# A change to a kernel

A Trainium2 kernel in Tile. Each change is traced through the code before it is run; then its result is given, and at the end why.

## The inputs

From the reference program:

~~~python
kernel_name = 'mk_conv_seq_d2_conv_nchw64_a5f704'
~~~

The reference program's inputs, by name, type and shape:

~~~text
x: float32 [8, 64, 64, 64]
L0_conv_wq: float32 [64, 64]
L0_conv_bq: float32 [64]
L0_conv_wk: float32 [64, 64]
L0_conv_bk: float32 [64]
L0_conv_wv: float32 [64, 64]
L0_conv_bv: float32 [64]
L1_conv_move1: float32 [1, 64, 1, 1]
L1_conv_w1: float32 [64, 64, 1, 1]
L1_conv_cb1: float32 [64]
L1_conv_gamma1: float32 [64]
L1_conv_beta1: float32 [64]
L1_conv_rm1: float32 [64]
L1_conv_rv1: float32 [64]
L1_conv_move3: float32 [1, 64, 1, 1]
L1_conv_w3: float32 [64, 64, 3, 3]
L1_conv_cb3: float32 [64]
L1_conv_gamma3: float32 [64]
L1_conv_beta3: float32 [64]
L1_conv_rm3: float32 [64]
L1_conv_rv3: float32 [64]
L1_conv_move5: float32 [1, 64, 1, 1]
L1_conv_w5: float32 [64, 64, 5, 5]
L1_conv_cb5: float32 [64]
L1_conv_gamma5: float32 [64]
L1_conv_beta5: float32 [64]
L1_conv_rm5: float32 [64]
L1_conv_rv5: float32 [64]
L1_conv_gw: float32 [64, 16]
L1_conv_gb: float32 [64]
~~~

## The kernel

This version passes the check below. Parts that the changes do not touch are left out, as marked.

~~~python
from contextlib import ExitStack
import concourse.bass as bass
import concourse.tile as tile
from concourse import mybir
from concourse._compat import with_exitstack
from concourse.masks import make_identity
F32 = mybir.dt.float32
BF16 = mybir.dt.bfloat16
I32 = mybir.dt.int32
AF = mybir.ActivationFunctionType
ALU = mybir.AluOpType
AX = mybir.AxisListType
PSUM = bass.MemoryType.PSUM
P = 128
C = 64
HH = 64
N = HH * HH
KS = (1, 3, 5)
QB = 512
NQ = N // QB
NK = N // P
ROWS = QB // HH
SPLIT = [slice(0, 224), slice(224, QB)]
H = C
# ... lines 25 to 28 left out
PARTS = ((slice(0, 384), 1), (slice(384, QB), 4))
LOW, HIGH = 1e-20, 1e20
@with_exitstack
def conv_seq_kernel(ctx, tc, x, wqv, wk, wv, w1, w3, w5, wtap, gw, out):
# ... lines 33 to 35 left out
    of = out.rearrange("b c h w -> (b c) (h w)")
    img = [slice(0, C), slice(C, P)]
    cp = ctx.enter_context(tc.tile_pool(name="const", bufs=1))
# ... lines 39 to 41 left out
    fp = ctx.enter_context(tc.tile_pool(name="fp", bufs=1))
    sm = ctx.enter_context(tc.tile_pool(name="small", bufs=2))
    dp = ctx.enter_context(tc.tile_pool(name="dram", bufs=2, space=bass.MemoryType.DRAM))
    ps_s = ctx.enter_context(tc.tile_pool(name="ps_s", bufs=2, space=PSUM))
    ps_a = ctx.enter_context(tc.tile_pool(name="ps_a", bufs=1, space=PSUM))
    ps_m = ctx.enter_context(tc.tile_pool(name="ps_m", bufs=2, space=PSUM))
    def m_tile(name):
        return ps_m.tile([P, QB], F32, tag="m", name=name)
    def x_tile(name):
        return xp.tile([P, N], F32, tag="x", name=f"x_{name}")
    def load_x(name, rows, queues=(nc.sync,)):
        xt = x_tile(name)
        for c in range(4):
            cols = bass.ts(c, N // 4)
# ... lines 56 to 82 left out
    ones = cp.tile([P, P], F32, tag="ones", name="ones")
    nc.vector.memset(ones, 1.0)
    ident = cp.tile([P, P], F32, tag="ident", name="ident")
    make_identity(nc, ident)
# ... lines 87 to 112 left out
    bv2 = cp.tile([P, 1], F32, tag="bv2", name="bv2")
    ngb = cp.tile([P, 1], F32, tag="ngb", name="ngb")
    inv = cp.tile([P, 3], F32, tag="inv", name="inv")
    def warm(n):
        t = m_tile("warm")
        for _ in range(n):
            nc.tensor.matmul(t[:, 0:P], ones, ones, start=True, stop=True)
    def projection():
        t = m_tile("mm_p")
        nc.tensor.matmul(t[:, 0:P], wq_s, wk_s, start=True, stop=True)
        nc.vector.tensor_copy(mm, t[:, 0:P])
    def key_bias():
        t = m_tile("kb_p")
        nc.tensor.matmul(t[:, 0:1], wk_s, bq_s, start=True, stop=True)
        nc.vector.tensor_copy(kb, t[:, 0:1])
    def vectors():
        nc.vector.tensor_scalar(inv, rv, BN_EPS, None, ALU.add)
        nc.vector.tensor_scalar(bv2, bv_s, 2.0, None, ALU.mult)
        nc.vector.tensor_scalar(ngb, gb_s, -1.0, None, ALU.mult)
        nc.scalar.activation(inv, inv, AF.Sqrt)
        nc.scalar.activation(lim[:, 2:3], ones[:, 0:1], AF.Exp)
    sf = cp.tile([P, 3], F32, tag="sf", name="sf")
    nm = cp.tile([P, 3], F32, tag="nm", name="nm")
    def weight_mean(n):
        one = slice(n, n + 1)
        nc.vector.tensor_reduce(nm[:, one], w_all[:, taps[n]], AX.X, ALU.add, negate=True)
        nc.vector.tensor_scalar(nm[:, one], nm[:, one], 1.0 / (C * KS[n] ** 2), None, ALU.mult)
    def weight_scale(n):
        one = slice(n, n + 1)
        nc.vector.tensor_reduce(
            sf[:, one], w_all[:, taps[n]], AX.X, ALU.add, apply_absolute_value=True
        )
        nc.vector.tensor_scalar(sf[:, one], sf[:, one], 1.0 / (C * KS[n] ** 2), None, ALU.mult)
# ... lines 146 to 149 left out
    def norms():
        nc.vector.reciprocal(inv, inv)
        nc.vector.tensor_tensor(inv, inv, gamma, ALU.mult)
        nc.vector.tensor_tensor(scale, inv, sf, ALU.mult)
        for i, (n, f) in enumerate(((1, 1 / 24), (2, 1 / 360), (2, 1 / 45))):
            nc.vector.tensor_scalar(frac[:, i : i + 1], scale[:, n : n + 1], f, None, ALU.mult)
        nc.vector.tensor_tensor(sh3, cb, rm, ALU.subtract)
        nc.vector.tensor_tensor(sh3, sh3, inv, ALU.mult)
        nc.vector.tensor_tensor(sh3, sh3, beta, ALU.add)
        nc.vector.tensor_reduce(shift, sh3, AX.X, ALU.add)
    diag = cp.tile([C, 3, C], F32, tag="diag", name="diag")
    nmb = cp.tile([P, 3, C], F32, tag="nmb", name="nmb")
    def mean_rows():
        for n in range(3):
            nc.vector.tensor_scalar(diag[:, n, :], ident[0:C, 0:C], nm[0:C, n : n + 1], None, ALU.mult)
    def mean_rows_out():
        pm = m_tile("nmb_p")
        nc.tensor.matmul(
            pm[:, 0 : 3 * C], ones[0:C, :], diag.rearrange("p n c -> p (n c)"), start=True, stop=True
        )
        nc.vector.tensor_copy(nmb, pm[:, 0 : 3 * C].rearrange("p (n c) -> p n c", c=C))
# ... lines 171 to 180 left out
        at = FIRST[k // 2] + k * r
        return wt[:, at : at + k, :].rearrange("p k c -> p (k c)")
    def weight_combinations(k):
# ... lines 184 to 186 left out
        def ones_():
# ... lines 188 to 193 left out
            if k == 5:
                ts(w[:, 0:2, :], w[:, 0:2, :], 5.0, None, ALU.mult)
        def twos(i, g):
            stt(e, g[k - 1], 4.0, g[k - 3], ALU.mult, ALU.add)
            if k == 5:
                stt(e, e, 4.0, g[0], ALU.mult, ALU.add)
                stt(o, g[3], 4.0, g[1], ALU.mult, ALU.add)
            for f in (2.0, -2.0):
                stt(w[:, i, :], o if k == 5 else g[1], f, e, ALU.mult, ALU.add)
                i += 1
        def ends():
            ts(e, g[0], 15.0 if k == 5 else 1.0, None, ALU.mult)
            ts(o, g[k - 1], -15.0 if k == 5 else 4.0, None, ALU.mult)
        steps = [ones_, lambda: twos(2, g)]
        if k == 5:
            steps.append(lambda: twos(4, g[::-1]))
        return steps + [ends]
    class Pair:
        def __init__(self, name, xt):
            self.name, self.x = name, xt
            self.xs = sm.tile([P, 8], F32, tag="xs", name=f"xs_{name}")
            self.q, self.x2, self.s, self.y1, self.acc, self.o = {}, {}, {}, {}, {}, {}
            self.sides = []
            self.es, self.r, self.joint, self.sc, self.gap, self.t = {}, {}, None, None, None, None
        def tile(self, pool, tag, i, shape=(P, QB), dtype=F32):
            return pool.tile(list(shape), dtype, tag=tag, name=f"{tag}_{self.name}_{i}")
        def mean_part(self, c, cols, scalar=False):
            if scalar:
                junk = sm.tile([P, N // 4], BF16, tag="cl", name=f"mean_{self.name}_{c}")
                nc.scalar.activation(
                    junk[:, 0 : cols.stop - cols.start],
                    self.x[:, cols],
                    AF.Identity,
                    accum_out=self.xs[:, c : c + 1],
                )
            else:
                nc.vector.tensor_reduce(self.xs[:, c : c + 1], self.x[:, cols], AX.X, ALU.add)
        def mean_sum(self, parts=4):
            self.xm = self.tile(sm, "xm", 0, (P, 1))
            nc.vector.tensor_reduce(self.xm, self.xs[:, 0:parts], AX.X, ALU.add)
        def mean_scores(self):
            self.pm = m_tile(f"pm_{self.name}")
            for b in range(2):
                nc.tensor.matmul(
                    self.pm[img[b], 0:1], mm[img[b], img[b]], self.xm[img[b]], start=True, stop=True
                )
# ... lines 240 to 245 stand in the diff
            self.v = self.tile(xp, "v", 0, (P, NK, P))
            wx = self.wx = self.tile(sm, "wx", 0, (P, C + 2))
            for b in range(2):
                nc.vector.tensor_copy(wx[img[b], 0:C], wv_s[img[b], img[b]])
# ... lines 250 to 255 stand in the diff
            nc.vector.tensor_copy(q[img[0]], self.pq[0][img[0]])
            nc.scalar.copy(q[img[1]], self.pq[1][img[1]])
        def early_values(self):
            pv = self.pv = acc_banks(f"pv_{self.name}_e")
            for i in range(4):
                for h in range(2):
                    for b in range(2):
                        nc.tensor.matmul(
                            pv[b][img[h], i * C : (i + 1) * C],
                            self.x[img[b], bass.ds(i * P + h * H, H)],
                            self.wx[img[b], 0:C],
                            start=True,
                            stop=True,
                        )
        def early_values_out(self):
            for b in range(2):
# ... lines 272 to 294 stand in the diff
            for b in range(2):
                nc.scalar.activation(
                    e[:, b, :], ps[:, b, :], AF.Exp, scale=1.0 / 8.0, bias=self.add[:, b, j, 1:2]
                )
            return e
        def early_unary(self):
            self.eu = self.tile(sm, "eu", 0, (P, 2, NK))
            nc.scalar.activation(self.eu[:, :, 0:4], self.add[:, :, :, 0], AF.Exp)
        def mean_to_queries(self, qb):
            q = self.q[qb]
            nc.vector.tensor_scalar(q, q, self.mx, None, ALU.subtract)
        def values(self, g, unary=True):
            pv = ps_s.tile([P, 2, QB], F32, tag="s", name=f"pv_{self.name}_{g}")
            w = C + 1
            for i in range(4):
                for h in range(2):
                    for b in range(2):
                        nc.tensor.matmul(
                            pv[img[h], b, i * w : (i + 1) * w],
                            self.x[img[b], bass.ds((4 * g + i) * P + h * H, H)],
                            self.wx[img[b], 0:w],
                            start=True,
                            stop=True,
                        )
            pvv = pv[:, :, 0 : 4 * w].rearrange("p b (t c) -> p b t c", c=w)
            nc.scalar.copy(
                self.v[:, 4 * g : 4 * g + 4, :].rearrange("p t (b c) -> p b t c", b=2),
                pvv[:, :, :, 0:C],
            )
            if unary:
                if g == 0:
                    self.eu = self.tile(sm, "eu", 0, (P, 2, NK))
                nc.scalar.activation(
                    self.eu[:, :, 4 * g : 4 * g + 4], pvv[:, :, :, C], AF.Exp
                )
        def unary_part(self, g):
            t = self.tile(sm, "cl", g)
            tv = t.rearrange("p (t b c) -> p b t c", b=2, c=C)
            nc.vector.tensor_tensor(
                tv,
                self.v[:, 4 * g : 4 * g + 4, :].rearrange("p t (b c) -> p b t c", b=2),
                self.eu[:, :, 4 * g : 4 * g + 4].unsqueeze(3).broadcast_to([P, 2, 4, C]),
                ALU.mult,
            )
            if g == 0:
                self.vu = t
            else:
                if g == 1:
                    old, self.vu = self.vu, self.tile(fp, "vu", 0)
                else:
                    old = self.vu
                nc.vector.tensor_tensor(self.vu, old, t, ALU.add)
        def unary_sum(self):
            for w in (2 * P, P):
# ... lines 349 to 369 stand in the diff
            for b in range(2):
                nc.vector.tensor_scalar(wu[img[b], img[b]], ones[img[b], 0:C], u[img[b]], None, ALU.mult)
            us = self.tile(sm, "us", 0, (P, NQ))
            ux = self.tile(sm, "ux", 0, (P, NQ))
            um = self.tile(sm, "um", 0, (P, NQ))
            def logits(nb, again):
                pu = m_tile(f"pu_{self.name}_{nb}_{again}")
                nc.tensor.matmul(pu, wu, self.x[:, bass.ts(nb, QB)], start=True, stop=True)
                return pu
            for nb in range(NQ):
                nc.vector.tensor_reduce(um[:, nb : nb + 1], logits(nb, 0), AX.X, ALU.max)
            top = self.tile(sm, "top", 0, (P, 1))
            nc.vector.tensor_reduce(top, um, AX.X, ALU.max, negate=True)
            for nb in range(NQ):
                one = slice(nb, nb + 1)
                eu = self.tile(sm, "cl", f"e{nb}")
                nc.scalar.activation(eu, logits(nb, 1), AF.Exp, bias=top, accum_out=us[:, one])
                nc.vector.scalar_tensor_tensor(
                    eu, eu, 1.0, self.x[:, bass.ts(nb, QB)], ALU.mult, ALU.mult, accum_out=ux[:, one]
                )
            su = self.tile(sm, "su", 1, (P, 1))
            xu = self.tile(sm, "xu", 0, (P, 1))
            nc.vector.tensor_reduce(su, us, AX.X, ALU.add)
            nc.vector.tensor_reduce(xu, ux, AX.X, ALU.add)
            nc.vector.reciprocal(su, su)
            nc.vector.tensor_tensor(xu, xu, su, ALU.mult)
            po = m_tile(f"pw_{self.name}")
            nc.tensor.matmul(po[:, 0:1], wv_s, xu, start=True, stop=True)
            self.ou = self.tile(sm, "ou", 0, (P, 1))
            nc.vector.tensor_tensor(self.ou, po[:, 0:1], bv2, ALU.add)
        def check(self, r, i, sides=(0, 1)):
            w = r.shape[-1]
            for side in sides:
                if w <= 8:
                    junk = self.tile(sm, "ck", f"{i}_{side}", (P, 8), BF16)
                else:
                    junk = self.tile(fp, "rc", f"ck_{i}_{side}", dtype=BF16)
                nc.scalar.activation(
                    junk[:, 0:w],
                    r,
                    AF.Sign,
                    bias=lim[:, side : side + 1],
                    scale=1.0 - 2.0 * side,
                    accum_out=fit[:, side, i : i + 1],
                )
        def query_tiles(self, qb, two=None):
            self.pq = (two or misc_banks)(f"pq_{self.name}_{qb}")
        def queries(self, qb, b):
            nc.tensor.matmul(
                self.pq[b][img[b], :],
                mm[img[b], img[b]],
                self.x[img[b], bass.ts(qb, QB)],
# ... lines 422 to 424 left out
        def queries_out(self, qb):
            q = self.q[qb] = self.tile(sm, "q", qb)
            nc.vector.tensor_scalar(q[img[0]], self.pq[0][img[0]], self.mx[img[0]], None, ALU.subtract)
            nc.scalar.activation(q[img[1]], self.pq[1][img[1]], AF.Identity, bias=self.nmx[img[1]])
# ... lines 429 to 436 left out
        def split_queries(self, qb, b, h):
            c = SPLIT[h]
            w = c.stop - c.start
            data = self.x[img[b], bass.ts(qb, QB)][:, c] if h == b else self.xc[img[h], 0:w]
            nc.tensor.matmul(
                self.pq[h][img[b], 0:w], mm[img[h], img[h]], data, start=True, stop=True
            )
        def split_queries_out(self, qb):
            q = self.q[qb] = self.tile(sm, "q", qb)
            data = [self.pq[h][:, 0 : c.stop - c.start] for h, c in enumerate(SPLIT)]
            nc.vector.tensor_scalar(q[:, SPLIT[0]], data[0], self.mx, None, ALU.subtract)
            nc.scalar.activation(q[:, SPLIT[1]], data[1], AF.Identity, bias=self.nmx)
        def scores(self, qb, j, neg=None, part=(slice(0, QB), 1), exp=True):
            cols, n = part
            w = cols.stop - cols.start
            name = f"{self.name}_{qb}_{cols.start}_{j}"
            ps = ps_s.tile([P, 2, QB], F32, tag="s", name=f"ps_{name}")
            for i in range(n):
                for h in range(2):
                    for b in range(2):
                        nc.tensor.matmul(
                            ps[img[h], b, i * w : (i + 1) * w],
                            self.x[img[b], bass.ds((n * j + i) * P + h * H, H)],
                            self.q[qb][img[b], cols],
                            start=True,
                            stop=neg is None,
                        )
            if not exp:
                return ps
            if neg is not None:
                for b in range(2):
                    nc.tensor.matmul(ps[:, b, :], ones[img[b], :], neg[img[b], :], start=False, stop=True)
            e = ep.tile([P, 2, QB], F32, tag="e", name=f"e_{name}")[:, :, 0 : n * w]
            nc.scalar.activation(e, ps[:, :, 0 : n * w], AF.Exp, scale=1.0 / 8.0)
            return e
        def weighted(self, qb, j, e, part=(slice(0, QB), 1)):
            cols, n = part
            w = cols.stop - cols.start
            if j == 0:
                self.acc[qb] = acc_banks(f"acc_{self.name}_{qb}_{cols.start}")
            for t in range(n * j, n * j + n):
                at = (t - n * j) * w
                for b in range(2):
                    for h in range(2):
                        nc.tensor.matmul(
                            self.acc[qb][h][img[b], 0:w],
                            self.v[img[h], t, img[b]],
                            e[img[h], b, at : at + w],
# ... lines 485 to 498 stand in the diff
            acc, w = self.acc.pop(qb), cols.stop - cols.start
            if cols.start == 0:
                self.o[qb] = [self.tile(fp, f"o{h}", qb) for h in range(2)]
            nc.scalar.copy(self.o[qb][0][:, cols], acc[0][:, 0:w])
            nc.vector.tensor_copy(self.o[qb][1][:, cols], acc[1][:, 0:w])
        def add_in_dram(self, qb, e, first=False):
            if first:
                self.sent = self.tile(dp, "es", qb, (4, 32, 4, QB // 2))
            out = self.sent.rearrange("g i q c -> (g i) (q c)")
            e = e.rearrange("p b c -> p (b c)")
            if first:
                nc.gpsimd.dma_start(out=out, in_=e)
            else:
                nc.gpsimd.dma_start(out=out, in_=e, accum_op=ALU.add)
        def send(self, qb):
            self.add_in_dram(qb, self.es.pop(qb))
        def gather(self, qb):
            self.parts = self.tile(ep, "e", f"parts_{qb}", (P, 4, QB // 2))
            for q in range(4):
                nc.sync.dma_start(
                    out=self.parts[32 * q : 32 * q + 32, :, :],
                    in_=self.sent[:, :, q, :].rearrange("g i c -> i g c"),
                )
        def fold_first(self, qb):
            two = [self.parts[:, 2 * i : 2 * i + 2, :] for i in range(2)]
            nc.vector.tensor_tensor(two[0], two[0], two[1], ALU.add)
            self.rc = self.tile(fp, "rc", qb, (P, QB // 2))
        def fold(self, qb):
            parts, f, t = self.parts, self.rc, self.parts[:, 0, :]
            nc.vector.tensor_tensor(f, parts[:, 0, :], parts[:, 1, :], ALU.add)
            nc.vector.transpose(out=t, in_=f)
        def fold_last(self, qb):
            t = self.parts[:, 0, :]
            nc.vector.tensor_reduce(
                rec, t.rearrange("p (k i) -> p k i", i=32), AX.X, ALU.add
            )
            nc.vector.reciprocal(rec, rec)
            nc.vector.transpose(out=self.rc, in_=rec.unsqueeze(2).broadcast_to([P, 8, 32]))
        def spread(self, qb):
            rows = self.tile(dp, "rc", qb, (4, QB // 2))
            nc.sync.dma_start(out=rows, in_=self.rc[0:P:32, :])
            self.r[qb] = self.tile(fp, "r", qb)
            for b in range(2):
                nc.sync.dma_start(
                    out=self.r[qb][img[b], :],
                    in_=rows[2 * b : 2 * b + 2, :].rearrange("s c -> (s c)").unsqueeze(0).broadcast_to([C, QB]),
                )
        def sums_wide(self, qb, part=(slice(0, QB), 1)):
            cols, n = part
            w = cols.stop - cols.start
            sums = m_tile(f"su_{self.name}_{qb}_{cols.start}")
            es = self.es.pop(qb)
            for i in range(n):
                for b in range(2):
                    nc.tensor.matmul(
                        sums[img[b], 0:w],
                        ones[:, 0:C],
                        es[:, b, i * w : (i + 1) * w],
# ... lines 557 to 560 left out
        def reciprocals_wide(self, qb, cols):
            if cols.start == 0:
                self.r[qb] = self.tile(fp, "r", qb)
            for a in range(cols.start, cols.stop, P):
                c = slice(a, min(a + P, cols.stop))
                sums, at = self.sums_p
                nc.vector.reciprocal(self.r[qb][:, c], sums[:, c.start - at : c.stop - at])
        def added(self, qb, cols=slice(0, QB)):
# ... lines 569 to 572 left out
        def finish(self, qb, cols=slice(0, QB)):
            x2 = self.x2[qb][:, cols]
            nc.vector.tensor_tensor(x2, x2, self.r[qb][:, cols], ALU.mult)
            nc.vector.scalar_tensor_tensor(
                x2, x2, self.ou, self.x[:, bass.ts(qb, QB)][:, cols], ALU.add, ALU.add
# ... lines 578 to 580 left out
        def join_blocks(self):
            y = [self.tile(sm, "cl", f"j{p}", (P, 2 * QB), BF16) for p in (P, C)]
            self.joint = y, self.tile(sm, "es", "j", (P, 2 * QB))
            for i in range(2):
                cols = bass.ts(i, QB)
                self.y1[NQ - 2 + i] = [t[:, cols] for t in y]
                self.s[NQ - 2 + i] = self.joint[1][:, cols]
        def signs(self, qb, r0=0, r1=ROWS, copy=nc.sync.dma_start):
            if qb not in self.y1:
                self.y1[qb] = [
                    sm.tile([p, QB], BF16, tag=f"y{p}", bufs=4, name=f"y{p}_{self.name}_{qb}")
# ... lines 592 to 596 left out
        def signs_wide(self, qb, n, r0=0, r1=ROWS, copies=(nc.sync.dma_start,) * 2):
# ... lines 598 to 620 left out
        def combine(self, k, y, d, f, t):
# ... lines 622 to 631 left out
            def plus_minus(i, a, by, b):
                for r in range(2):
# ... lines 634 to 636 left out
                    else:
                        stt(out, a, by, b, ALU.mult, op)
            if k == 5:
                d, d4 = d
                def differences():
                    tt(d, y[:, 0:10, :], y[:, 2:12, :], ALU.subtract)
                    nc.vector.tensor_scalar(d4, d, 4.0, None, ALU.mult)
# ... lines 644 to 647 left out
                def second():
                    stt(f[:, 2], pairs(y, 3), -9.0, f[:, 2], ALU.mult, ALU.add)
                    tt(f[:, 3], pairs(d4, 0), pairs(d4, 4), ALU.add)
                def third():
                    stt(ends(f), pairs(d, 2), -17.0, f[:, 3], ALU.mult, ALU.add)
                    plus_minus(0, one(2, 1), None, one(2, 0))
                def fourth():
                    for r in range(2):
                        stt(
                            t[:, 4 + 2 * r : 6 + 2 * r, :], one(0, 0), 2.0 - 4.0 * r, one(0, 1), ALU.mult, ALU.add
# ... lines 658 to 660 left out
            def differences():
                tt(d[:, 0:8, :], y[:, 0:8, :], y[:, 2:10, :], ALU.subtract)
                stt(f[:, 0], pairs(y, 1), -4.0, pairs(y, 3), ALU.mult, ALU.add)
                plus_minus(0, one(0, 1), None, one(0, 0))
            def last():
                a = pairs(d, 1)
                for r in range(2):
                    stt(
                        t[:, 4 + 2 * r : 6 + 2 * r, :], a[:, :, 0:w], 4.0 * r - 2.0, a[:, :, w:], ALU.mult, ALU.subtract
                    )
                stt(ends(f), pairs(d, 0), 4.0, pairs(d, 2), ALU.mult, ALU.subtract)
# ... lines 672 to 720 left out
        def gap_column(self):
            if self.gap is None:
                self.gap, self.n_gaps = self.tile(sm, "gap", 0, (P, 2 * NQ)), 0
# ... lines 724 to 728 left out
        def hold(self, z, i, n, by, vector=False):
# ... lines 730 to 734 left out
            if vector:
                nc.vector.tensor_scalar(out, z, frac[:, by : by + 1], None, ALU.mult)
            else:
                nc.scalar.activation(out, z, AF.Identity, scale=frac[:, by : by + 1])
        def join(self, z, i, n):
            out = self.t[:, i : i + n, :].rearrange("p n w -> p (n w)")
            nc.vector.scalar_tensor_tensor(out, z, frac[:, 1:2], out, ALU.mult, ALU.add)
# ... lines 742 to 751 left out
        def end_products(self, qb):
            sv = self.s[qb].rearrange("p (q r) -> p q r", q=2)
            for n, at in ((6, 0), (7, 3 * HH)):
                out = sv[:, :, at : at + HH]
                nc.vector.scalar_tensor_tensor(
                    out, self.t[:, n, :].rearrange("p (q w) -> p q w", w=HH), 6.0, out, ALU.mult, ALU.add
                )
            self.t = None
        def add_pair(self, qb, n):
            sv = self.s[qb].rearrange("p (q i r) -> p q i r", q=2, i=2)
            x = self.pairs[:, n].rearrange("p q i w -> p q (i w)")
            for i, by in enumerate(((-4.0, -4.0), (1.0, 4.0), (1.0, 0.25))[n]):
                gap = dict(accum_out=self.gap_column()) if n == 2 else {}
                out = sv[:, :, i, :]
                nc.vector.scalar_tensor_tensor(out, x, by, out, ALU.mult, ALU.add, **gap)
        def rows(self, qb):
            return qb * ROWS, ROWS, self.y1[qb]
        def joint_rows(self, r0, r1):
            y = [t[:, r0 * HH : r1 * HH] for t in self.joint[0]]
            return N // HH - 2 * ROWS + r0, r1 - r0, y
        def conv_tap(self, rows, z, b, h, n, i, first, last):
# ... lines 773 to 775 left out
            else:
                r, c = TAPS[n][i]
                src = sy[n][0] if h == b else (self.sc3, self.sc)[n - 1]
                data = src[img[h], bass.ds(r0 + r, nr), c : c + HH]
# ... lines 780 to 786 left out
        def convs_out(self, rows, z, n, late=False):
# ... lines 788 to 800 left out
            for h in range(len(z[n])):
                gap = dict(accum_out=self.gap_column()) if n == 2 and (late or h == 1) else {}
                if late and (n, h) == (2, 0):
                    side = self.tile(fp, ("vu", "xc")[len(self.sides)], "late", (P, w))
# ... lines 805 to 808 left out
                else:
                    nc.vector.scalar_tensor_tensor(
                        s, z[n][h][:, 0:w], scale[:, n : n + 1], s, ALU.mult, ALU.add, **gap
# ... lines 812 to 815 left out
        def gate_mean(self):
            self.ga = self.tile(sm, "ga", 0, (P, 1))
            self.n_mean = self.n_gaps
            nc.vector.tensor_reduce(self.ga, self.gap[:, 0 : self.n_gaps], AX.X, ALU.add)
        def gate_logits(self):
            self.pg = m_tile(f"pg_{self.name}")
# ... lines 822 to 834 left out
        def gate_out(self):
            self.gt = self.tile(sm, "gt", 0, (P, 1))
            nc.scalar.activation(self.gt, self.pg[:, 0:1], AF.Exp, bias=ngb, scale=-1.0 / N)
            nc.vector.tensor_scalar(self.gt, self.gt, 1.0, None, ALU.add)
            nc.vector.reciprocal(self.gt, self.gt)
        def store(self, qb, rows, parts=1):
            s, x2, w = self.s.pop(qb), self.x2.pop(qb), QB // parts
            for i in range(parts):
                c = bass.ts(i, w)
                nc.vector.scalar_tensor_tensor(s[:, c], s[:, c], self.gt, x2[:, c], ALU.mult, ALU.add)
# ... lines 845 to 871 left out
        for at in range(max(len(seq) for seq in seqs.values())):
# ... lines 873 to 893 left out
    def mix_rows(q, c):
# ... lines 895 to 917 left out
        for _, h, b, (n, i, _) in order:
            if n == ("q",):
                q[0].split_queries(q[1], b, h)
            elif n == (1,):
                if left[n] == 2:
                    p.z1 = m_tile(f"z{p.name}_{qb}_1")
                p.conv_tap((r0, ROWS, y), [[p.z1]], b, 0, 0, 0, True, True)
            else:
                if banks5 is None:
                    banks5 = score_banks(f"z{p.name}_{qb}_5")
                if n[0] == 3:
                    if acc is None:
                        acc = acc_banks(f"z{p.name}_{qb}_3")
                    z = acc[n[1] // 4][:, bass.ts(n[1] % 4, 2 * HH)]
                elif n[1] in (4, 5):
                    z = banks5[0][:, bass.ts(n[1] - 4, 2 * HH)]
                elif n[1] < 4:
                    z = banks5[1][:, bass.ts(n[1], 2 * HH)]
                else:
                    if ends is None:
                        ends = m_tile(f"z{p.name}_{qb}_5e")
                    z = ends[:, bass.ts(n[1] - 6, 2 * HH)]
# ... lines 940 to 949 left out
            elif n == (3, 3):
                p.hold(acc[0], 0, 4, 0)
        if c is not None:
            p.join(ends[:, 0 : 4 * HH], 6, 2)
            p.join(banks5[1], 0, 4)
    def one_bank(name):
        return [m_tile(name)]
    def banks(pool, tag):
        def two(name):
            t = pool.tile([P, 2, QB], F32, tag=tag, name=name)
            return [t[:, 0, :], t[:, 1, :]]
        return two
    quarters = [slice(c * N // 4, (c + 1) * N // 4) for c in range(4)]
    score_banks = banks(ps_s, "s")
    def score_tiles(name):
        return [ps_s.tile([P, 2, QB], F32, tag="s", name=f"{name}_{h}")[:, 0, :] for h in range(2)]
    def acc_banks(name):
        return [ps_a.tile([P, QB], F32, tag=f"acc{h}", name=f"{name}_{h}") for h in range(2)]
    def misc_banks(name):
        return [m_tile(f"{name}_{h}") for h in range(2)]
    def rows_of(pr):
        return slice(pr * P, (pr + 1) * P)
    def attend(pairs, early):
        pending = None
        n_blocks = n_pairs * NQ
        def block(g):
            return pairs[g // NQ], g % NQ
        def rows(g):
            return pairs[g // NQ], pairs[g // NQ].rows(g % NQ)
        def plan(g):
            at = {}
            def put(i, f, *a):
                at.setdefault(i, []).append((f, a))
            pr, qb = divmod(g, NQ)
            def nx():
                return pairs[pr + 1]
            if g >= 1:
                p, b = block(g - 1)
                put(0, p.weighted_out, b)
                put(0, p.send, b)
                put(0, p.gather, b)
            def both():
                q = block(g + 1) if g + 1 < n_blocks else None
                mix_rows(q, rows(g - 3) if g >= 3 else None)
            if g >= 1:
                put(0, both)
# ... lines 996 to 1001 stand in the diff
                put(1 if pr else 3, pairs[g // NQ].unary_out)
            if g == 1:
                put(5, mean_rows_out)
            if g >= 3:
                p3, b3 = block(g - 3)
                put(1, p3.begin_rows, b3)
                put(2, p3.sums_of_pairs)
                put(3, p3.odd_powers)
                put(3, p3.end_products, b3)
                put(4, p3.add_pair, b3, 0)
                put(8, p3.add_pair, b3, 1)
                put(9, p3.add_pair, b3, 2)
            if g >= 1:
                put(5, p.fold_first, b)
                put(6, p.fold, b)
                put(7, p.fold_last, b)
                put(8, p.spread, b)
                put(9, p.check_block, b, 0)
                put(11, p.check_block, b, 1)
                at0 = 13 if g < n_blocks - 1 else 11
                put(at0, p.added, b)
                put(at0 + 2, p.finish, b)
                put(at0 + (3 if g < n_blocks - 1 else 4), p.signs_wide, b, 2)
                put(at0 + (5 if g < n_blocks - 1 else 6), p.signs_wide, b, 1)
                put(at0 + 7, p.signs, b)
            if g + 2 < n_blocks:
                put(2, lambda: block(g + 2)[0].copy_x(block(g + 2)[1], (g + 2) // NQ * P))
            if 2 <= g < n_blocks - 1:
                p2, b2 = block(g - 2)
                for i in range(5):
                    put(18 + i, p2.row_step, b2, 5, i)
                put(22, p2.row_copies, 5)
                for i in range(2):
                    put(23 + i, p2.row_step, b2, 3, i)
                put(24, p2.row_copies, 3)
            if g == n_blocks - 4:
                put(14, p.copy_tile)
            if qb == 2 and pr >= 1:
                put(11, pairs[pr - 1].gate_mean)
                put(13, pairs[pr - 1].gate)
            if qb in (2, 3) and pr >= 1:
                for i in range(NQ // 2):
                    put((15, 12)[qb - 2] + 4 * i, pairs[pr - 1].store, NQ // 2 * (qb - 2) + i, rows_of(pr - 1))
            if g == 0:
                for i in range(NQ):
                    if i > 0:
# ... lines 1048 to 1062 left out
            if pr + 1 < n_pairs:
                if qb == 2:
                    def begin():
                        pairs[pr + 1] = Pair(str(pr + 1), x_tile(str(pr + 1)))
                    def load(cols):
                        nc.sync.dma_start(out=nx().x[:, cols], in_=xf[rows_of(pr + 1), cols])
                    put(1, begin)
                    for c in range(8):
                        put(9 + 2 * c, load, bass.ts(c, N // 8))
                if qb == 3:
                    for c in range(8):
                        cols = slice(c * QB, (c + 1) * QB)
                        put(14 + 2 * c, lambda c=c, cols=cols: nx().mean_part(c, cols, True))
                    put(30, lambda: nx().mean_sum(8))
                if qb >= 4:
                    for h in range(2):
                        i = 2 * (qb - 4) + h
                        put(14 + 8 * h, lambda i=i: nx().values(i))
                        put(17 + 8 * h, lambda i=i: nx().unary_part(i))
                    if qb == NQ - 1:
                        put(28, lambda: nx().unary_sum())
            if g == n_blocks - 1:
                put(1, pairs[-1].join_blocks)
            return at
        def plan_last():
            at, (first, _) = {}, PARTS
            for i, steps in plan(n_blocks - 1).items():
                at[i * QB // first[0].stop] = steps
            def put(i, f, *a):
                at.setdefault(i, []).append((f, a))
            p, b = pairs[-1], NQ - 1
            cols = first[0]
            r1 = cols.stop // HH
            put(NK - 5, lambda: mix(None, rows(n_blocks - 3), one_bank, score_banks))
            put(NK - 2, lambda: mix(None, (p, p.joint_rows(0, 6)), one_bank, score_banks))
            put(NK, p.weighted_out, b, cols)
            put(NK + 1, p.added, b, cols)
            put(NK + 1, p.sums_wide, b, first)
            put(NK + 1, p.reciprocals_wide, b, cols)
            put(NK + 2, p.finish, b, cols)
            put(NK + 3, lambda: p.check(p.r[b][:, cols], n_blocks - 1))
            put(NK + 4, p.signs_wide, b, 2, 0, r1)
            put(NK + 5, p.signs_wide, b, 1, 0, r1)
            put(NK + 6, p.signs, b, 0, r1)
            return at
        for g in range(n_blocks):
            pr, qb = divmod(g, NQ)
            last = g == n_blocks - 1
            at = plan_last() if last else plan(g)
            p = pairs[pr]
            parts = PARTS if last else ((slice(0, QB), 1),)
            steps = [(part, j) for part in parts for j in range(NK // part[1])]
            for i, (part, j) in enumerate(steps):
                first = g == 0 and j < len(early)
                e = early[j] if first else p.scores(qb, j, None, part)
# ... lines 1118 to 1124 stand in the diff
            assert not at, at.keys()
        pending[0].weighted(*pending[1], pending[2])
        pending[0].summed(*pending[1])
        p, b = pairs[-1], NQ - 1
        part = PARTS[1]
        cols = part[0]
        r0, r1 = cols.start // HH, ROWS
        p.weighted_out(b, cols)
        p.sums_wide(b, part)
        p.added(b, cols)
        p.reciprocals_wide(b, cols)
        p.check(p.r[b][:, cols], n_pairs * (NQ + 1), (0,))
        p.finish(b, cols)
        for n in (2, 1):
            p.signs_wide(b, n, r0, r1, None)
            p.copy_signs(b, n, r0, r1, (nc.vector.tensor_copy, nc.gpsimd.tensor_copy))
        p.signs(b, r0, r1, nc.gpsimd.tensor_copy)
        def acc_bank(h):
            return lambda name: [ps_a.tile([P, QB], F32, tag=f"acc{h}", name=name)]
        def count(side):
            p.check(p.r[b][:, cols], n_pairs * (NQ + 1), (side,))
        mix(None, (p, p.joint_rows(6, 12)), acc_bank(0), score_banks, True)
        p.gate_mean()
        mix(None, (p, p.joint_rows(12, 16)), acc_bank(1), score_banks, True, [(count, 1)])
        p.gate_logits()
# ... lines 1150 to 1155 stand in the diff
        p.gate_out()
        p.sides_in()
# ... lines 1158 to 1165 stand in the diff
            nc.scalar.dma_start(out=of[rows_p, bass.ts(i, QB)], in_=p.s[i])
        p.store(2, rows_p, parts=2)
        good = sm.tile([P, 1], I32, tag="good", name="good")
        nc.vector.tensor_copy(good, pb[:, 0:1])
        for i in range(3, NQ):
            p.store(i, rows_p)
        return good
    with tc.manual_schedule():
        first = Pair("0", xt)
        warm(6)
        projection()
        vectors()
        key_bias()
        warm(6)
        first.mean_part(0, quarters[0])
        first.query_tiles(0, score_tiles)
        for b in range(2):
            first.queries(0, b)
        first.early_queries(0)
        early = [first.scores(0, j, exp=False) for j in range(2)]
        first.mean_part(1, quarters[1], True)
        first.mean_part(2, quarters[2])
        for c in range(2):
            first.mean_part(3 + c, slice(N * (6 + c) // 8, N * (7 + c) // 8), c == 1)
        first.value_tiles()
        first.early_values()
        load_weights()
        first.mean_sum(5)
        first.mean_scores()
        first.mean_scores_out()
# ... lines 1196 to 1205 stand in the diff
    with tc.If(n_good < P):
        neg = fp.tile([P, QB], F32, tag="t5", name="neg")
        nc.vector.memset(neg, 0.0)
        with tc.For_i(0, n_pairs * P, P) as row:
            rows = bass.ds(row, P)
            p = Pair("g", load_x("g", rows))
            for c in range(4):
                p.mean_part(c, quarters[c])
# ... lines 1214 to 1219 stand in the diff
                p.values(g, unary=False)
            for qb in range(NQ):
                mix((p, qb), None)
                for h in range(QB // P):
                    part = sm.tile([P, 2, NQ], F32, tag="part", name=f"part_{qb}_{h}")
                    for kb_ in range(NQ):
                        ps = ps_s.tile([P, 2, QB], F32, tag="s", name=f"px_{qb}_{h}_{kb_}")
                        for b in range(2):
                            nc.tensor.matmul(
                                ps[:, b, :],
                                p.q[qb][img[b], bass.ts(h, P)],
                                p.x[img[b], bass.ts(kb_, QB)],
                                start=True,
                                stop=True,
                            )
                        nc.vector.tensor_reduce(part[:, :, kb_], ps, AX.X, ALU.max)
                    nm = sm.tile([P, 2], F32, tag="nmx", name=f"nmx_{qb}_{h}")
                    nc.vector.tensor_reduce(nm, part, AX.X, ALU.max, negate=True)
                    pn = m_tile(f"pn_{qb}_{h}")
                    for b in range(2):
                        nc.tensor.matmul(
                            pn[C * b : C * b + 1, 0:P], nm[:, b : b + 1], ident, start=True, stop=True
                        )
                        nc.vector.tensor_copy(
                            neg[C * b : C * b + 1, bass.ts(h, P)], pn[C * b : C * b + 1, 0:P]
                        )
                for j in range(NK):
                    e = p.scores(qb, j, neg)
                    p.weighted(qb, j, e)
                    p.summed(qb, j, e)
                p.weighted_out(qb)
                p.sums_wide(qb)
                p.reciprocals_wide(qb, slice(0, QB))
                p.added(qb)
                p.finish(qb)
            p.copy_tile()
            for qb in range(NQ):
                for n in (1, 2):
                    p.signs_wide(qb, n)
            for qb in range(NQ):
                p.signs(qb)
                mix(None, (p, p.rows(qb)), acc_banks, score_banks)
            p.gate_mean()
            p.gate()
            for qb in range(NQ):
                p.store(qb, rows)
# ... lines 1266 to 1314 left out
~~~

## The check

Each version is built for the chip and then run in the instruction-level simulator with its race detector on. The run must end, and the outputs must be finite and agree with the reference within bounds. A version can fail by a data race, a semaphore race, a deadlock, NaN or inf, wrong values, a read of memory that it has not written, or a refusal by the build. The simulator fills memory that was never written with NaN and refuses most reads of bytes that still belong to an earlier tile. Tile gives a tile its slot at its first write; tiles of one tag take their slots in the order in which the code first writes them, while other ready work may be reordered; a deadlock over slots is found when the kernel is built. The race detector takes semaphore waits and drains, with what follows from them, as order. Queue order serves between TensorE's matmuls and transposes, except in the row-tile case below; on another engine it does not order a compute instruction's write after an earlier compute instruction's read, whatever the distance. It also counts as data races, when nothing orders them, two engines on one PSUM bank and 32-partition quadrant, reads included; two matmuls from different row tiles of one tiling mode into one bank and quadrant; and two Pool instructions in which different Q7 cores both read or both write the same 16 partitions, the cores being counted from each operand's start partition. A wait on an engine's compute instruction covers its earlier compute instructions. Most reads of SBUF or PSUM bytes last written under another tensor's name are refused, padding included.

## Change 1, to the kernel above

~~~diff
--- before.py
+++ after.py
@@ -240,6 +240,7 @@
         def mean_scores_out(self):
             self.mx = self.tile(sm, "mx", 0, (P, 1))
             nc.vector.tensor_scalar(self.mx, self.pm[:, 0:1], 1.0 / N, None, ALU.mult)
+        def minus_mean_scores(self):
             self.nmx = self.tile(sm, "nmx", 0, (P, 1))
             nc.vector.tensor_scalar(self.nmx, self.pm[:, 0:1], -1.0 / N, None, ALU.mult)
         def value_tiles(self):
@@ -250,6 +251,10 @@
         def value_weights(self, tiles=True):
             if tiles:
                 self.value_tiles()
+            else:
+                nc.vector.tensor_scalar(
+                    self.wx[:, C + 1 : C + 2], self.pm[:, 0:1], -1.0 / (8 * N), None, ALU.mult
+                )
             nc.vector.tensor_tensor(self.wx[:, C : C + 1], self.mx, kb, ALU.add)
         def early_queries(self, qb):
             q = self.q[qb] = self.tile(sm, "q", qb)
@@ -272,23 +277,23 @@
                 nc.scalar.copy(
                     self.v[:, 0:4, img[b]], self.pv[b][:, 0 : 4 * C].rearrange("p (t c) -> p t c", c=C)
                 )
-        def early_columns(self):
-            nc.vector.tensor_scalar(self.wx[:, C + 1 : C + 2], self.nmx, 1.0 / 8.0, None, ALU.mult)
-            pb = misc_banks(f"pb_{self.name}_e")
-            for i in range(4):
+        def early_columns(self, i0):
+            if i0 == 0:
+                self.add = self.tile(sm, "add", 0, (P, 2, 4, 2))
+            pb = misc_banks(f"pb_{self.name}_e{i0}")
+            for i in range(2):
                 for h in range(2):
                     for b in range(2):
                         nc.tensor.matmul(
                             pb[b][img[h], 2 * i : 2 * i + 2],
-                            self.x[img[b], bass.ds(i * P + h * H, H)],
+                            self.x[img[b], bass.ds((i0 + i) * P + h * H, H)],
                             self.wx[img[b], C : C + 2],
                             start=True,
                             stop=True,
                         )
-            self.add = self.tile(sm, "add", 0, (P, 2, 4, 2))
             for b in range(2):
                 nc.vector.tensor_copy(
-                    self.add[:, b], pb[b][:, 0:8].rearrange("p (t c) -> p t c", c=2)
+                    self.add[:, b, i0 : i0 + 2], pb[b][:, 0:4].rearrange("p (t c) -> p t c", c=2)
                 )
         def early_exponentials(self, ps, j):
             e = ep.tile([P, 2, QB], F32, tag="e", name=f"e_{self.name}_e{j}")
@@ -349,21 +354,21 @@
                 nc.vector.tensor_tensor(
                     self.vu[:, 0:w], self.vu[:, 0:w], self.vu[:, w : 2 * w], ALU.add
                 )
-            su = self.tile(sm, "su2", 0, (P, 2))
-            nc.vector.tensor_reduce(su, self.eu, AX.X, ALU.add)
-            self.eub = self.tile(sm, "cl", "s")[:, 0:P]
+            nc.vector.tensor_reduce(self.vu[:, P : P + 2], self.eu, AX.X, ALU.add)
+        def unary_end(self):
+            self.po = m_tile(f"po_{self.name}")
+            nc.tensor.matmul(self.po[:, 0 : P + 2], ones, self.vu[:, 0 : P + 2], start=True, stop=True)
+        def unary_out(self):
+            po = self.po
+            su, raw = (self.tile(sm, n, 0, (P, 1)) for n in ("su", "raw"))
             for b in range(2):
-                nc.vector.tensor_scalar(self.eub[:, img[b]], ones[:, 0:C], su[:, b : b + 1], None, ALU.mult)
-        def unary_end(self):
-            po = self.po = m_tile(f"po_{self.name}")
-            nc.tensor.matmul(po[:, 0:1], self.vu[:, 0:P], ones[:, 0:1], start=True, stop=True)
-            nc.tensor.matmul(po[:, 1:2], self.eub, ones[:, 0:1], start=True, stop=True)
-        def unary_out(self):
-            su = self.tile(sm, "su", 0, (P, 1))
-            nc.vector.reciprocal(su, self.po[:, 1:2])
+                nc.vector.reciprocal(su[img[b]], po[img[b], P + b : P + b + 1])
             self.check(su, n_pairs * NQ + int(self.name))
+            nc.vector.scalar_tensor_tensor(
+                self.tile(sm, "cl", "o")[:, 0:P], po[:, 0:P], 1.0, ident, ALU.mult, ALU.mult, accum_out=raw
+            )
             self.ou = self.tile(sm, "ou", 0, (P, 1))
-            nc.vector.scalar_tensor_tensor(self.ou, self.po[:, 0:1], su, bv2, ALU.mult, ALU.add)
+            nc.vector.scalar_tensor_tensor(self.ou, raw, su, bv2, ALU.mult, ALU.add)
         def shifted_unary(self):
             u = self.tile(sm, "u", 0, (P, 1))
             nc.vector.tensor_tensor(u, self.mx, kb, ALU.add)
@@ -485,14 +490,14 @@
                             start=(t == 0),
                             stop=(t == NK - 1),
                         )
-        def summed(self, qb, j, e, dram=False):
+        def summed(self, qb, j, e, dram=False, begin=nc.vector):
             if dram and j in DRAM_TILES:
                 self.add_in_dram(qb, e, j == DRAM_TILES[0])
             elif j == 0:
                 self.first = e
             elif j == 1:
                 self.es[qb] = self.tile(sm, "es", qb, (P, 2, QB))[:, :, 0 : e.shape[-1]]
-                nc.vector.tensor_tensor(self.es[qb], self.first, e, ALU.add)
+                begin.tensor_tensor(self.es[qb], self.first, e, ALU.add)
             else:
                 nc.vector.tensor_tensor(self.es[qb], self.es[qb], e, ALU.add)
         def weighted_out(self, qb, cols=slice(0, QB)):
@@ -996,6 +1001,7 @@
             if qb == 4 and pr + 1 < n_pairs:
                 put(1, lambda: nx().mean_scores())
                 put(1, lambda: nx().mean_scores_out())
+                put(1, lambda: nx().minus_mean_scores())
                 put(2, lambda: nx().value_weights())
             if qb == 0 and pr >= 1 or g == 1:
                 put(1 if pr else 3, pairs[g // NQ].unary_end)
@@ -1118,7 +1124,8 @@
                 new = (p, (qb, j, e), part)
                 if pending is not None:
                     pending[0].weighted(*pending[1], pending[2])
-                    pending[0].summed(*pending[1], g < n_blocks - 1)
+                    begin = nc.gpsimd if pending[2] == PARTS[1] else nc.vector
+                    pending[0].summed(*pending[1], g < n_blocks - 1, begin)
                 for f, a in at.pop(i, ()):
                     f(*a)
                 pending = new
@@ -1150,6 +1157,8 @@
         nb_ = sm.tile([P, 1], F32, tag="nb", name="nb")
         nc.vector.tensor_reduce(nb_, fit, AX.XY, ALU.add)
         nc.vector.tensor_scalar(nb_, nb_, n_pairs * (16.0 * NQ + 2.0) - 16.0 + 2 * QB, None, ALU.is_equal)
+        pb = m_tile("pb")
+        nc.tensor.matmul(pb[:, 0:1], ones, nb_, start=True, stop=True)
         pre = acc_banks("pre")
         for i in range(2):
             nc.tensor.matmul(pre[i], ident, p.x2[i], start=True, stop=False)
@@ -1158,8 +1167,6 @@
         diag_g = sm.tile([P, P], F32, tag="diag_g", bufs=1, name="diag_g")
         nc.scalar.activation(diag_g, ident, AF.Identity, scale=p.gt)
         rows_p = rows_of(n_pairs - 1)
-        pb = m_tile("pb")
-        nc.tensor.matmul(pb[:, 0:1], ones, nb_, start=True, stop=True)
         for i in range(2):
             nc.tensor.matmul(pre[i], diag_g, p.s[i], start=False, stop=True)
             nc.scalar.copy(p.s[i], pre[i])
@@ -1196,10 +1203,12 @@
         warm(3)
         first.early_values_out()
         first.value_weights(False)
-        first.early_columns()
+        first.minus_mean_scores()
+        first.early_columns(0)
         early = [first.early_exponentials(ps, j) for j, ps in enumerate(early)]
+        first.mean_to_queries(0)
+        first.early_columns(2)
         first.early_unary()
-        first.mean_to_queries(0)
         mix((first, 1), None)
         good = attend([first] + [None] * (n_pairs - 1), early)
     n_good = nc.values_load(good[0:1, 0:1])
@@ -1214,6 +1223,7 @@
             p.mean_sum()
             p.mean_scores()
             p.mean_scores_out()
+            p.minus_mean_scores()
             p.value_weights()
             p.shifted_unary()
             for g in range(NQ):
~~~

### Trace

1. The hunks, in order.
- a. `nmx` moves into a new `minus_mean_scores`, which reads PSUM `pm` (tag "m", bufs 2).
- b. `value_weights(False)` writes `wx[:, 65:66]` from `pm` with factor -1/(8N).
- c. `early_columns(i0)` runs twice, two key tiles each. It takes two "m" tiles per call and fills `add[:, b, i0:i0+2]`.
- d. `unary_sum` reduces `eu` into `vu[:, 128:130]`. `unary_end` becomes one matmul of 130 columns into `po` ("m"). `unary_out` reads `po` per image, takes a diagonal through `ident` into `raw`, and uses a "cl" junk tile.
- e. `summed` gains `begin`, the engine of the j == 1 add.
- f. `plan` calls `minus_mean_scores` at qb 4, step 1.
- g. `begin` is `nc.gpsimd` for `PARTS[1]`.
- h. The `pb` matmul ("m") moves ahead of `pre` and `gate_out`.
- i. The prologue is reordered.
- j. The fallback calls `minus_mean_scores`.

2. Hunks a, f, j. Is `nmx` written before its reads in `queries_out` and `split_queries_out`? At all three call sites `minus_mean_scores` follows `mean_scores_out`. At qb 4 both sit in step 1, adjacent. In the prologue it precedes `mix((first, 1), None)`. In the fallback it precedes `mix((p, qb), None)`. Every path writes it first.

3. Hunk b, the value. Old: `nmx`/8 = pm·(-1/N)/8. New: pm·(-1/(8N)), with 8N = 32768, a power of two, so the number is identical. With `tiles=True` column 65 is unwritten, but `values` reads `wx[img[b], 0:w]` with w = 65, columns 0 to 64. Only `early_columns` reads `C : C + 2`, after `value_weights(False)` has written both columns.

4. Slots of "m" in the prologue. Order of first writes from `pm` on: `pm`, `warm(3)`, `pb_e0_0`, `pb_e0_1`, `pb_e2_0`, `pb_e2_1`, then the tiles of `mix`. With `pm` and `warm` live, both slots are taken. `warm` has no reader and frees after its matmuls. `pm` frees after `mx`, `wx[:, 65]` and `nmx`, three VectorE instructions traced before `early_columns(0)` that depend on nothing later. So both `pb_e0` tiles get slots. `pb_e2` needs the two copies of `pb_e0` into `add`, which are traced before it. No cycle forms.

5. Hunk c by hand. i0 = 0: i = 0 reads x columns 0–63 and 64–127 into `pb[b]` columns 0:2, i = 1 reads 128–255 into columns 2:4. The copy takes `pb[b][:, 0:4]` as (t = 2, c = 2) into `add[:, b, 0:2]`, shape (128, 2, 2). i0 = 2: columns 256–511 go to `add[:, b, 2:4]`. Row tile b writes only tile `pb[b]`, so different row tiles use different banks. Within a bank each matmul has start and stop set. The Trainium skill, PSUM — Partial Sum Buffer, states that a first matmul clears written-bits and not data, so columns 0:2 survive the write to 2:4.

6. Readers of `add`. `early` holds `range(2)` tiles, so `early_exponentials` reads `add[:, b, j, 1:2]` for j = 0, 1, written by call 0. `early_unary` reads `add[:, :, :, 0]`, all four t, and is traced after `early_columns(2)`. `add` is allocated once, at i0 == 0. `mean_to_queries(0)` still follows the two raw `scores(exp=False)` and precedes the scores in `attend`. Both reads are covered.

7. Hunk d, the columns of `vu`. `vu` is the (128, 512) fp tile from g == 1. The folds w = 256 and w = 128 leave the sum in 0:128, laid out (b c). The second fold reads 128:256. The new reduce then overwrites 128:130 on the same engine, a write after a read. Queue order does not cover it, but the accesses are on one tile and Tile emits the semaphore for that dependency. `eu` is (128, 2, 32), and reducing X gives (128, 2), matching the slice. All 32 columns of `eu` were already read by the old reduce at the same place.

8. The matmul. `ones` is K = 128, M = 128 and the moving operand has 130 columns, 520 bytes of one bank. `po[m, n]` = Σ_p vu[p, n] on every partition m. The diagonal m = n = 64b + c equals the old `vu.T @ ones`. Column 128 + b holds the total of `eu` for image b, which the old `eub` gave on partitions `img[b]`. `reciprocal(su[img[b]], po[img[b], P + b])` reads column 128 on partitions 0–63 and 129 on 64–127, so all of `su` is written before `check`.

9. The diagonal. `(po[:, 0:P] * 1.0) * ident` with `accum_out=raw` has one PSUM input and one SBUF input, which is legal for VectorE. The same form with two mults and `accum_out=ux` in `shifted_unary` yields a row sum. Could an off-diagonal inf times 0 give NaN? Every row of `po` holds the same 128 values, each of which is some row's diagonal, so they are finite whenever the old result was. All readers of `po` are on VectorE, and `check` on ScalarE reads SBUF `su`: no bank is shared between reading engines.

10. Lifetimes. `vu` (fp, bufs 1) is read by `unary_end` as before. The "cl" tile `eub`, held from `unary_sum` to the next block, disappears. Its replacement is written once and never read, so "cl" pressure falls. `raw` adds a small tag while `su2` goes.

11. Hunks e and g. `pending[2] == PARTS[1]` compares tuples of a slice and an int, which Python allows. `PARTS[1]` has w = 128, n = 4, so j runs 0 to 7 and `e` is the full (128, 2, 512). At j = 1 GpSimd adds `first` and `e` into a new "es" tile, all fp32 SBUF starting at partition 0, so each Q7 core keeps its own 16 partitions and PSUM is untouched. `dram` is False there, since g = n_blocks - 1. The j = 2 add on VectorE reads `es` behind a cross-engine wait. The last `summed` outside the loop keeps the default. Printed Pool neighbours are DMA triggers and the later `gpsimd.tensor_copy` calls in `copy_signs` and `signs`. Those depend on `finish`, which depends on `sums_wide`, which depends on this `es`, so a semaphore chain orders them. The bodies of `row_step` and `copy_tile` are left out. The slot rotation of "es" and "e" is unchanged.

12. Hunk h. Order of "m" writes: the tiles of the last `mix`, `pg`, `pb`. `pb` now comes before `gate_out` reads `pg`, so both are live: two slots of two. `pb` needs the tile before `pg` to be released. The two final `mix` calls use `acc_bank` and `score_banks`. Any "m" tile still read after `gate_logits` would have to be read in `sides_in`, whose body is left out. The printed `sides` tiles come from pool fp with tags "vu" and "xc", in SBUF. `nb_` needs `fit`, complete after `count(1)` inside the last `mix`. `pb` is released by the `good` copy, and no printed "m" allocation lies between. `pre` uses ps_a banks, so the start flag of `pb` does not reach its open groups.

13. The constant in `nb_`. The number and widths of `check` calls are unchanged: `unary_out` still checks a (128, 1) `su` at the same index.

14. Weighing. No fault follows from the printed lines. The riskiest new accesses are the early `pb` tile beside `pg`, closed by `bufs=2` on ps_m, and the GpSimd write of `es`, closed by the tile dependency through `nc.vector.tensor_tensor(self.es[qb], self.es[qb], e, ALU.add)`. A slot cycle or a Pool neighbour in omitted lines remains possible. The version is expected to pass.

Verdict before the run: it passes the check (chance of passing: 85 in 100).

### Result

The version passed the check. It also gave the right result on a Trainium2 chip.

## Why change 1 passed

A near version deadlocked:

~~~text
DeadlockException: Deadlock detected!
Tile pb_0_e0_1_239 (needed by I-241, InstMatmult from kernel.py::287) is waiting for a slot of tag 'm' of pool 'ps_m' (bufs=2); all of that tag's slots are held by pb_0_e0_0_238, pm_0_224.
If the tiles on a line above must be live at the same time, raise bufs= for their tag or give some of them another tag.
  line 1321, in kernel: with tile.TileContext(nc) as tc:
~~~

From that version to this one:

~~~diff
--- before.py
+++ after.py
@@ -1204,7 +1204,7 @@
         first.early_values_out()
         first.value_weights(False)
+        first.minus_mean_scores()
         first.early_columns(0)
         early = [first.early_exponentials(ps, j) for j, ps in enumerate(early)]
-        first.minus_mean_scores()
         first.mean_to_queries(0)
         first.early_columns(2)
~~~

The tightest place is tag "m" of `ps_m`, `bufs=2`, in the prologue. `early_columns(0)` calls `misc_banks`, and its matmuls alternate between `pb[0]` and `pb[1]` in the innermost `for b in range(2)`, so both tiles must be live together and take both slots. `pm` must therefore be released first, and a tile is released only after its last reader.

The change split the read of `pm` for `nmx` into `minus_mean_scores`. This version traces `first.minus_mean_scores()` before `first.early_columns(0)`, so all three reads of `pm` (`mx`, `wx[:, C + 1 : C + 2]`, `nmx`) come before the `pb` matmuls.

The near version put that call after `early_exponentials`. Its message names the state: `pb_0_e0_1_239`, needed by I-241, waits while `pb_0_e0_0_238` and `pm_0_224` hold both slots. `pb[0]` is not freed, since its remaining matmuls follow I-241 on TensorE. `pm` is not freed, likely because under `tc.manual_schedule()` the `nmx` instruction stays behind the VectorE copies into `add`, and one of those needs `pb[1]`.

The rule, no more live tiles of a tag than `bufs`, comes from the message and the code. That deadlock was found at build, so no program reached a chip. The passing version was also right on a Trainium2 chip.

The trace in hindsight. The forecast was right. Step 4 decided it: it listed the "m" tiles in order and freed `pm` after `mx`, `wx[:, 65]` and `nmx`, all traced before `early_columns(0)`, which is the order the near version broke. Step 14 ranked the early `pb` tile and the GpSimd write of `es` as riskiest and left out the `pm` release, where a near version did fail. Steps 11 and 12 rested on left-out lines (`row_step`, `copy_tile`, `sides_in`), and step 9 took the row sum of `accum_out` from a like form in `shifted_unary`. The pass settles these: no slot cycle, no reported Pool race, right values.

To carry over. When a read of a PSUM tile is moved into a separate call, list the tiles of its tag that are live up to that call and compare with `bufs`. Under `tc.manual_schedule()`, a step that needs both slots of a two-slot tag at once must come after the last reader of the earlier tile, if that reader would otherwise stay behind an instruction on its engine that needs the second slot.
